# A change to a kernel

A Trainium2 kernel in raw Bass. Each change is traced through the code before it is run; then its result is given, and at the end why.

## The inputs

From the reference program:

~~~python
kernel_name = 'mk_gnn_preln_d1_gnn_r32_bc9a25'
~~~

The reference program's inputs, by name, type and shape:

~~~text
x: float32 [3125, 64]
src: int32 [53125]
dst: int32 [53125]
edge_attr_64: float32 [53125, 64]
L0_gnn_u: float32 [1, 16]
L0_gnn_W1a: float32 [128, 128]
L0_gnn_b1a: float32 [128]
L0_gnn_W1b: float32 [64, 128]
L0_gnn_b1b: float32 [64]
L0_gnn_W2a: float32 [128, 128]
L0_gnn_b2a: float32 [128]
L0_gnn_W2b: float32 [64, 128]
L0_gnn_b2b: float32 [64]
L0_gnn_Wr: float32 [64, 128]
L0_gnn_br: float32 [64]
~~~

## The kernel

This version passes the check below. Parts that the changes do not touch are left out, as marked.

~~~python
import math
from contextlib import ExitStack
import concourse.bass as bass
from concourse import mybir
ORDER = "OOOO" + "CO" * 8 + "O" * 7
TILE_A, TILE_B = 116, 115
def lane_edges(E):
    lanes, e = [], 0
    for kind in ORDER:
        for fill in (128,) * 16 if kind == "O" else (TILE_A, TILE_B) * 8:
            lanes += [e + p if p < fill and e + p < E else -1 for p in range(128)]
            e += fill
    assert e >= E
    return lanes
def gnn_layer(nc, x_chunks, x, src_cols, dst, dst_blocks, dst_cols, edges_T, w_early, w_late, out):
    f32, i32, bf16 = mybir.dt.float32, mybir.dt.int32, mybir.dt.bfloat16
    ALU, ACT, AX = mybir.AluOpType, mybir.ActivationFunctionType, mybir.AxisListType
    N, D = x.shape
    HID = 128
    EP = edges_T.shape[1]
    GE, BE, K = 1024, 512, 8
    NG, NBK, NP = EP // GE, EP // BE, EP // GE // 2
    E_REAL = 53125
    NB, BN = 25, 125
    NQ, PK = NB + 1, 2 * K
# ... lines 26 to 29 left out
    UNIT, UNITS = TILE_A + TILE_B, K // 2
    assert (UNIT + NB) // 2 <= 128
    O_PAIRS = [i for i in range(NP) if ORDER[i] == "O"]
    C_PAIRS = [i for i in range(NP) if ORDER[i] == "C"]
    O_GROUPS = [2 * i + v for i in O_PAIRS for v in (0, 1)]
    C_GROUPS = [2 * i + v for i in C_PAIRS for v in (0, 1)]
    BLOCK = [HB if kind == "O" else UNIT for kind in ORDER]
    LEAD = [26 if kind == "O" else 30 for kind in ORDER]
    EDGE0 = [2 * KW * sum(BLOCK[:i]) for i in range(NP + 1)]
# ... lines 39 to 46 left out
    MAGIC = 1.5 * 2 ** 23
    EPS = 1e-5
    PAIRS = [5, 5, 5, 2, 1, 1]
    NPH = len(PAIRS)
    CH = NPH
    STARTS = [sum(PAIRS[:ph]) for ph in range(NPH + 1)]
    assert STARTS[-1] == len(O_PAIRS)
    FIRST_GROUP = [2 * O_PAIRS[STARTS[ph]] for ph in range(NPH)] + [NG]
    END_GROUP = [2 * O_PAIRS[STARTS[ph + 1] - 1] + 2 for ph in range(NPH)] + [2 * C_PAIRS[-1] + 2]
    def expected(ph):
        edges = sum(min(E_REAL, EDGE0[i + 1]) - EDGE0[i] for i in O_PAIRS[STARTS[ph]:STARTS[ph + 1]])
        return edges / NB
    C = [math.ceil((expected(ph) + 4 * math.sqrt(expected(ph))) / 128) for ph in range(NPH)]
    ROOM = [32 * math.ceil((C[ph] * 128 - expected(ph) + 4.5 * math.sqrt(expected(ph))) / 32) for ph in range(NPH)]
    LEAST = [C[ph] * 128 - ROOM[ph] for ph in range(NPH)]
    assert all(0 < ROOM[ph] <= min(256, C[ph] * 128) for ph in range(NPH))
    BEGIN = [sum(C[:ph]) * NB * 128 for ph in range(NPH)]
    SLOTS = sum(C) * NB * 128
    SPILL = 2 * GE * max(PAIRS)
    RW, SW = HID + 16, HID + 2
    MARK, ONE, DEST = HID, HID + 1, HID + 2
    HW = DEST + 1
# ... lines 69 to 77 left out
    HR, PR = 2, 4
    MIDDLE = 127.5
    SCALE = 256
# ... lines 81 to 84 left out
    PAIRS_BEFORE_CLEAR = 2
# ... lines 86 to 89 left out
    RR = 4
# ... lines 91 to 93 left out
    for ph in sorted(range(NPH + 1), key=lambda ph: END_GROUP[ph] + AFTER_PHASE[ph]):
        m = min(512 // SW, TPR // TB[ph])
        for b0 in range(0, NB, m):
            sum_rounds.append(("sum", ph, b0, min(m, NB - b0)))
    tail_rounds = [v for v in sum_rounds if v[1] == NPH - 1]
# ... lines 99 to 101 left out
    def matmuls(v):
        kind, ph, b0, m = v
        return m * TB[ph] if kind == "sum" else 5
    ROUNDS_FROM, FULL_FROM, EARLY_SHARE, SHARE, C_SHARE, MOST = 7, 10, 10, 23, -8, 32
    FIRST_BAD = 4 + 2 * NPH
    rounds = []
    after = [[] for _ in range(NG)]
    queues = [[v for v in sum_rounds if v[1] != NPH - 1], node_rounds]
    def ready(v, g):
        kind, ph = v[:2]
        return kind != "sum" or g >= END_GROUP[ph] + AFTER_PHASE[ph]
    room = 0
    for g in range(NG):
        units = [("perm", C_GROUPS.index(g - 1), u, 0) for u in range(UNITS)] if g - 1 in C_GROUPS else []
# ... lines 116 to 118 left out
        if g % 2 == 0 and g // 2 + 1 in C_PAIRS:
            after[g].append(len(rounds))
            rounds.append(("ccount", C_PAIRS.index(g // 2 + 1), 0, 0))
        if g % 2 == 1 and g // 2 + 1 in C_PAIRS:
            after[g].append(len(rounds))
            rounds.append(("crank", C_PAIRS.index(g // 2 + 1), 0, 0))
# ... lines 125 to 127 left out
        for queue in queues:
            while queue and ready(queue[0], g) and room >= matmuls(queue[0]):
# ... lines 130 to 136 left out
    sum_no = {r: n for n, r in enumerate(r for r, v in enumerate(rounds) if v[0] == "sum")}
    perm_no = {r: n for n, r in enumerate(r for r, v in enumerate(rounds) if v[0] == "perm")}
    taken_by = [sum(v[0] != "perm" for v in rounds[:r + 1]) for r in range(len(rounds))]
    copied_by = [sum(v[0] == "perm" for v in rounds[:r + 1]) for r in range(len(rounds))]
    round_of = {n: r for r, n in sum_no.items()}
    first_round = [min(r for r, v in enumerate(rounds) if v[0] == "sum" and v[1] == ph) for ph in range(NPH + 1)]
    last_perm = [rounds.index(("perm", c, UNITS - 1, 0)) for c in range(len(C_GROUPS))]
    def last_touch(r):
        kind, ph, b0, m = rounds[r]
        return max([q for q in range(r) if rounds[q][0] == "sum" and rounds[q][2] < b0 + m and b0 < rounds[q][2] + rounds[q][3]],
                   default=None)
    with ExitStack() as ctx:
        def sb(name, shape, dt=f32):
            return ctx.enter_context(nc.sbuf_tensor(name, shape, dt))
        def sem(name):
# ... lines 152 to 158 stand in the diff
        bucket_row = sb("bucket_row", [128, NQ])
        all_rows = sb("all_rows", [128, 128], bf16)
        base = sb("base", [1, NPH, NQ])
        zeros = sb("zeros", [128, 4 * RW])
        warm = sb("warm", [1, 1])
        we_in = sb("we_in", [128, HID])
        wl = sb("wl", [128, 643])
        wc = sb("wc", [HID, HID])
# ... lines 167 to 194 left out
        eq_all = sb("eq", [128, 2, PK, NQ], bf16)
        twos_all = sb("twos", [128, 2, PK // 2, NQ], bf16)
        fours_all = sb("fours", [128, 2, PK // 4, NQ], bf16)
        slot_t = sb("slot_t", [128, PK, NQ])
        pos = sb("pos", [128, PK])
        pos_i = sb("pos_i", [128, PB, K], i32)
        region_fill = sb("region_fill", [1, NQ])
# ... lines 202 to 212 left out
        src_b = sb("src_b", [128, PK], bf16)
        bucket_bt = sb("bucket_bt", [128, NB, PK], bf16)
        eq_c = sb("eq_c", [128, NB, PK], bf16)
        picked = sb("picked", [128, NB, PK])
        wx = sb("wx", [128, 2, PK])
        slot_x = sb("slot_x", [128, 2, PK])
        dest_x = sb("dest_x", [128, 2, PK])
        slot_no = sb("slot_no", [128, 2, 128])
        unit_row = sb("unit_row", [128, K + 1, 2])
        unit_p = sb("unit_p", [128, 2])
        bucket_p = sb("bucket_p", [128, 1])
# ... lines 224 to 231 stand in the diff
        sbar = sb("sbar", [BN, 2, 3, HID])
        flat_pay2 = pay2[:].rearrange("p r u w -> p (r u w)")
        sbarT, zt, z1T = (flat_pay2[:, k * 6 * BN:(k + 1) * 6 * BN].rearrange("p (q n) -> p q n", q=2) for k in range(3))
        ot = xs
        slots_dram = nc.dram_tensor("slots_dram", (SLOTS + SPILL + 2 * GE, RW), f32, kind="Internal").ap()
        pairs_dram = nc.dram_tensor("pairs_dram", (C_SLOTS, 2 * RW), f32, kind="Internal").ap()
        proj_dram = nc.dram_tensor("proj_dram", (N, HID), f32, kind="Internal").ap()
        flat_rows = rows[:].rearrange("p r t w -> p (r t w)")
        NS = NB * (PK + 1)
        steps_a, steps_b = (flat_rows[0:UNITS * NB, k * NS:(k + 1) * NS].rearrange("p (b t) -> p b t", b=NB) for k in range(2))
        node_row = flat_rows[:, 0:NB * BN]
        s_row = flat_rows[:, NB * BN:NB * BN + SW]
        pg = flat_rows[:, 3400:3400 + HID]
        s_ea = flat_rows[:, 3600:3600 + HID]
        s_miss = flat_rows[0:1, 3800:3800 + 3 * BN]
        s_onehot = pay[:].rearrange("p u k w -> p (u k w)")[:, 0:NB * BN].rearrange("p (b i) -> p b i", b=NB)
# ... lines 248 to 254 stand in the diff
            hTt="h_transposed", hTe="hT_evacuated",
# ... lines 256 to 262 stand in the diff
            rec="reciprocal_counts", sb="mean_made", sT="mean_transposed", sTe="mean_T_evacuated", z="z_made", za="z_added", zr="z_relu",
            o="out_made", oe="out_added", out="out_stored", flag="flag_set")
        S = {k: sem(v) for k, v in names.items()}
        s_x = [sem(f"x_loaded_{part}") for part in range(len(X_PARTS))]
        s_xr, s_ones = sem("x_rows_loaded"), sem("hT_ones_loaded")
        s_w = [sem("early_weights_loaded"), sem("late_weights_loaded")]
        s_we = [sem(f"edge_weights_loaded_{u}") for u in range(WB)]
# ... lines 270 to 272 left out
        s_fill = [sem(f"regions_cleared_{ph}") for ph in range(NPH)]
# ... lines 274 to 290 left out
        def scatters_of(u, n):
            return 16 * sum(KT[O_GROUPS[a]] for a in range(u, n, PB))
# ... lines 293 to 301 left out
        parts_after = [sum(c < c1 for c, n in hT_parts) for c0, c1 in X_PARTS]
        ONES_EARLY = X_PARTS[0][1] * BN
        def hT_part_of(node):
            return sum(c * BN <= node for c, n in hT_parts)
# ... lines 306 to 316 left out
        def _(sp):
# ... lines 318 to 328 left out
            def load_dst(g):
                if g >= DB:
                    sp.wait_ge(S["oh"], KW * (g - DB + 1))
                sp.dma_start(dstb[node_half(g), g % DB // 2, :], dst[g * GE:(g + 1) * GE].rearrange("(o e) -> o e", o=1).to_broadcast((WS, GE))
                             ).then_inc(s_dst[g % DB], 16)
            def load_edge_weights(u):
                sp.dma_start(pw[rest_half(u), u, :, :], w_early[WS + 1:WS + 1 + D, :].unsqueeze(1).to_broadcast((D, KW, HID))).then_inc(s_we[u], 16)
            def clear(ph, piece):
# ... lines 337 to 339 left out
                sp.dma_start(per[b0:b1, LEAST[ph]:, :].rearrange("b (p t) w -> p b (t w)", t=2),
                             zeros[0:n, 0:2 * RW].unsqueeze(1).to_broadcast((n, b1 - b0, 2 * RW))).then_inc(s_fill[ph], 16)
            def clear_chunks(piece):
                b0, b1 = CLEAR_PIECES[piece]
                per = pairs_dram[C_BEGIN:C_BEGIN + NB * C_CAP, :].rearrange("(b s) w -> b s w", b=NB)
                sp.dma_start(per[b0:b1, C_LEAST:, :].rearrange("b (p t) w -> p b (t w)", t=2),
                             zeros[0:C_ROOM // 2, :].unsqueeze(1).to_broadcast((C_ROOM // 2, b1 - b0, 4 * RW))).then_inc(s_cfill, 16)
# ... lines 347 to 354 left out
            sp.dma_start(hT[D:D + 1, ONES_EARLY:N].rearrange("o (a p) -> o a p", p=BN),
                         ones_row[:, 0:BN].unsqueeze(1).to_broadcast((1, (N - ONES_EARLY) // BN, BN))).then_inc(s_ones, 16)
# ... lines 357 to 372 left out
            def load_round(r):
                kind, ph, b0, m = rounds[r]
                if kind != "sum":
# ... lines 376 to 379 left out
                elif r == first_round[ph]:
                    for u in range(PB):
                        sp.wait_ge(s_sc[u], scatters_of(u, 2 * STARTS[ph + 1]))
# ... lines 383 to 386 left out
            for g in range(3, NG):
# ... lines 388 to 390 left out
                for ph in range(1, NPH):
# ... lines 392 to 408 left out
            for upto, parts in zip(OUT_AT, OUT_PARTS):
                hi = tails[upto - 1][1] + tails[upto - 1][2]
                sp.wait_ge(S["oe"], upto)
                for p0, p1 in parts:
                    sp.dma_start(o_v[p0:p1, lo:hi, :], ot[p0:p1, lo:hi, :]).then_inc(S["out"], 16)
                lo = hi
            sp.wait_ge(S["out"], 16 * sum(len(parts) for parts in OUT_PARTS))
# ... lines 416 to 426 left out
        def _(pool):
            G = nc.gpsimd
            def count(t, pattern, first, down):
                return G.iota(t, pattern=pattern, base=first, channel_multiplier=down, allow_small_or_imprecise_dtypes=True)
            G.memset(ident[:], 0.0).then_inc(S["id"], 1)
# ... lines 432 to 436 left out
            pool.wait_ge(S["id"], 1)
            G.affine_select(out=ident[:], in_=ident[:], compare_op=ALU.not_equal, fill=1.0, base=0,
                            pattern=[[-1, 128]], channel_multiplier=1).then_inc(S["id"], 1)
            pool.wait_ge(S["id"], 2)
            G.memset(ones_row[:], 1.0).then_inc(S["ones"], 1)
            G.memset(hT[D:D + 1, 0:ONES_EARLY], 1.0).then_inc(S["ones"], 1)
            pool.wait_ge(S["ones"], 3)
# ... lines 444 to 458 stand in the diff
            count(marks[:], [[1, BN]], 1, 0).then_inc(S["const"], 1)
            count(slot_no[:], [[1, 2], [2, 128]], 0, 0)
            count(spare[:], [[128 * UNITS, CR], [128, UNITS]], 0, 1)
            count(unit_row[:], [[1, K + 1], [0, 2]], 0, 0)
            count(c_first[:], [[C_CAP, NB]], C_BEGIN, 0).then_inc(S["late"], 1)
            pool.wait_ge(S["pad"], 1)
            for g in range(NG):
                if g in C_GROUPS:
                    c = C_GROUPS.index(g)
# ... lines 468 to 475 left out
                n = O_GROUPS.index(g)
                u = n % PB
                if n == 2 * PAIRS_BEFORE_CLEAR:
                    pool.wait_ge(s_fill[0], 16 * len(CLEAR_PIECES))
                if n and n % 2 == 0 and n // 2 in STARTS:
                    pool.wait_ge(s_fill[STARTS.index(n // 2)], 16 * len(CLEAR_PIECES))
# ... lines 482 to 493 left out
            with pool.If(is_bad > 0):
                G.iota(node_row.rearrange("p (b i) -> p b i", b=NB), pattern=[[1, NB], [NB, BN]], base=0, channel_multiplier=0,
# ... lines 496 to 504 left out
        def _(dve):
            V = nc.vector
            done = [0]
            def link(ins):
                done[0] += 1
                ins.then_inc(S["v"], 1)
                dve.wait_ge(S["v"], done[0])
            def center(part):
                b0, b1 = X_PARTS[part]
                dve.wait_ge(s_x[part], 16 * len(HALVES))
                link(V.tensor_reduce(stat[:, 0, b0:b1], xs[:, b0:b1, :], axis=AX.X, op=ALU.add))
                link(V.tensor_scalar(stat[:, 0, b0:b1], stat[:, 0, b0:b1], 1.0 / D, None, ALU.mult))
                V.tensor_tensor(xc[:, b0:b1, :], xs[:, b0:b1, :], stat[:, 0, b0:b1].unsqueeze(2).to_broadcast((BN, b1 - b0, D)),
                                ALU.subtract).then_inc(S["xc"], 1)
            def variance(part):
                b0, b1 = X_PARTS[part]
                dve.wait_ge(S["sq"], part + 1)
                link(V.tensor_reduce(stat[:, 1, b0:b1], ot[:, b0:b1, :], axis=AX.X, op=ALU.add))
                V.tensor_scalar(stat[:, 1, b0:b1], stat[:, 1, b0:b1], 1.0 / D, EPS, ALU.mult, ALU.add).then_inc(S["var"], 1)
            def make_h(part):
# ... lines 525 to 528 left out
                V.tensor_tensor(h[:, b0:b1, :], xc[:, b0:b1, :], stat[:, 3, b0:b1].unsqueeze(2).to_broadcast((BN, b1 - b0, D)),
                                ALU.mult).then_inc(S["h"], 1)
# ... lines 531 to 539 left out
            link(V.tensor_scalar(lane[:, 0:RUNS[1], :], lane[:, 0:RUNS[1], :], 1.0 / PER_NODE, MAGIC, ALU.mult, ALU.add))
            link(V.tensor_scalar(lane[:, 0:RUNS[1], :], lane[:, 0:RUNS[1], :], -MAGIC, place[:], ALU.add, ALU.add))
            dve.wait_ge(s_src, 16)
            link(V.tensor_scalar(srci[:], src_in[:], 1.0 / NB, 0.5 / NB - 0.5, ALU.mult, ALU.add))
            make_h(0)
            link(V.tensor_scalar(srci[:], srci[:], MAGIC, -MAGIC, ALU.add, ALU.add))
            link(V.tensor_scalar(srci[:], srci[:], float(BN - 1), None, ALU.min))
            link(V.scalar_tensor_tensor(srcq[:], srci[:], -float(NB), src_in[:], ALU.mult, ALU.add))
            def ranks_a(j):
                i = O_PAIRS[j]
# ... lines 550 to 556 stand in the diff
                twos_two = twos.rearrange("p (m s) b -> p m s b", s=2)
                V.tensor_tensor(fours, twos_two[:, :, 0, :], twos_two[:, :, 1, :], ALU.add).then_inc(S["rc"], 1)
# ... lines 559 to 566 stand in the diff
                    u = n % PB
                    if n >= PB:
# ... lines 569 to 574 stand in the diff
                link(V.tensor_scalar(lane[:, RUNS[1]:NP, :], lane[:, RUNS[1]:NP, :], -MAGIC, place[:], ALU.add, ALU.add))
            def chunk_marks():
                dve.wait_ge(S["late"], 1)
                V.memset(pay2[:].rearrange("p r u (h w) -> p (r u h) w", w=RW)[:, :, HW:RW], 0.0)
# ... lines 579 to 585 stand in the diff
                link(V.scalar_tensor_tensor(unit_p[:, 0:1], bucket_p[:], -float(UNITS), place[:], ALU.mult, ALU.add))
                link(V.tensor_scalar(unit_p[:, 0:1], unit_p[:, 0:1], 2.0, None, ALU.mult))
                link(V.tensor_scalar(unit_p[:, 1:2], unit_p[:, 0:1], 1.0, None, ALU.add))
            def chunk_steps(q):
                UB = UNITS * NB
                units = unit_row[0:UB].rearrange("p u s -> p (u s)")[:, 0:PK + 1].unsqueeze(1).to_broadcast((UB, NB, PK + 1))
                buckets = bucket_row[0:UB, 0:NB].unsqueeze(2).to_broadcast((UB, NB, PK + 1))
                link(V.tensor_scalar(steps_a, units, unit_p[0:UB, q:q + 1], 2.0 - SCALE, ALU.is_equal, ALU.mult))
                V.tensor_scalar(steps_b, buckets, bucket_p[0:UB, :], float(SCALE), ALU.is_equal, ALU.mult)
                link(V.scalar_tensor_tensor(steps_a, buckets, bucket_p[0:UB, :], steps_a, ALU.is_gt, ALU.mult))
                link(V.scalar_tensor_tensor(steps_b, units, unit_p[0:UB, q:q + 1], steps_b, ALU.is_gt, ALU.mult))
                link(V.tensor_tensor(steps[:, q], steps_a, steps_b, ALU.add))
            def chunk_rows(r):
                kind, n, _, _ = rounds[r]
                i = C_PAIRS[n]
                link(V.tensor_copy(src_b[:], srcq[:, 2 * i:2 * i + 2, :].rearrange("p g k -> p (g k)")))
                V.tensor_tensor(eq_c[:], src_b[:].unsqueeze(1).to_broadcast((128, NB, PK)), bucket_bt[:], ALU.is_equal).then_inc(S["eqc"], 1)
            def unit_onehots(r):
# ... lines 604 to 607 left out
                if u == 0:
# ... lines 609 to 611 left out
                    V.tensor_scalar(hid[:, c % HR, :, DEST], dest_x[:, c // 2 % 2, K * (c % 2):K * (c % 2) + K], 1.0 / SCALE, MIDDLE / 2, ALU.mult, ALU.add
                                    ).then_inc(S["hm"], 1)
                for t in range(2):
                    k = K * (c % 2) + 2 * u + t
                    last = V.tensor_scalar(perm[:, n % PR, 256 * t:256 * t + 256], slot_no[0:TILE_A].rearrange("p h s -> p (h s)"),
                                           slot_x[0:TILE_A, c // 2 % 2, k:k + 1], None, ALU.is_equal)
                last.then_inc(S["ohp"], 1)
            def take_row_counts(r):
                dve.wait_ge(S["ag"], r + 1)
                V.tensor_scalar(rows_m[:], bank[0:UNITS * NB, 4 + r % 2, 0:2], 0.5 + 2.0 ** -10, MAGIC, ALU.mult, ALU.add).then_inc(S["tk"], 1)
                dve.wait_ge(S["tk"], taken_by[r])
                V.tensor_scalar(rows_b[:], rows_m[:].unsqueeze(2).to_broadcast((UNITS * NB, 2, 128)), -MAGIC, None, ALU.add).then_inc(S["rb"], 1)
            def take_chunk_ranks(r):
# ... lines 625 to 637 stand in the diff
                    dve.wait_ge(S["ak"], copied_by[r])
                    V.tensor_tensor(pos_c[:, c % CR, :], pay2[:, c % CR, :, DEST], spare[:, c % CR, :], ALU.max).then_inc(S["posc"], 1)
            def onehot(g):
                dve.wait_ge(s_dst[g % DB], 16 * (g // DB + 1))
                if g >= EB:
                    dve.wait_ge(S["H"], g - EB + 1)
                for a in range(-(-KT[g] * KW // K)):
                    p = node_half(g)
                    V.tensor_scalar(eo[p, g % EB, a * HB:(a + 1) * HB], dstb[p, g % DB // 2, a * HB:(a + 1) * HB], lane[p, g // 2, a:a + 1], None,
                                    ALU.is_equal).then_inc(S["oh"], 1)
            def hots(r):
# ... lines 649 to 653 left out
                if kind != "sum":
# ... lines 655 to 658 left out
                for t in range(m * TB[ph]):
                    last = V.tensor_scalar(oh2[:, r % 2, t, :], marks[:], rows[:, sum_no[r] % RR, t, MARK:ONE], None, ALU.is_equal)
                last.then_inc(S["oh2"], 1)
# ... lines 662 to 665 left out
            def take(r):
# ... lines 667 to 669 left out
                taken.add(r)
# ... lines 671 to 677 left out
                if kind == "sum":
                    if last_touch(r) is None:
# ... lines 680 to 682 left out
                    V.tensor_tensor(sums[:, b0:b0 + m, :], sums[:, b0:b0 + m, :], summed(r), ALU.add).then_inc(S["tk"], 1)
                elif kind == "h":
                    dve.wait_ge(s_xr, 16 * len(HALVES))
                    V.tensor_tensor(xr[:, b0:b0 + m, :], xr[:, b0:b0 + m, :], bank[0:BN, 4 + r % 2, 0:m * D].rearrange("p (b f) -> p b f", f=D),
                                    ALU.add).then_inc(S["tk"], 1)
                elif kind == "z":
                    V.tensor_scalar(zh[:, b0 * BN:(b0 + m) * BN], bank[:, 4 + r % 2, 0:m * BN], z_bias[:], None, ALU.add).then_inc(S["tk"], 1)
                else:
                    seen = bank[0:1, 4 + r % 2, 0:4 * NBK].rearrange("p (m a i v h) -> p m a v i h", m=2, a=2, v=2, h=2)
                    first = lane[0:1, :, :].rearrange("p i (h a) -> p a i h", a=2)
                    for a in range(2):
                        for v in range(2):
                            near = first[:, a]
                            V.tensor_tensor(beside[:, 0, v, a, :].rearrange("p (i h) -> p i h", h=2), seen[:, 0, a, v], near, ALU.subtract)
                            last = V.tensor_tensor(beside[:, 1, v, a, :].rearrange("p (i h) -> p i h", h=2), near, seen[:, 1, a, v], ALU.subtract)
                    last.then_inc(S["tk"], 1)
                    dve.wait_ge(S["tk"], taken_by[r])
                    link(V.tensor_reduce(beside_most[:], beside[:].rearrange("p m v a e -> p (m v) (a e)"), axis=AX.X, op=ALU.max))
                    link(V.tensor_tensor(beside_most[:], beside_most[:], beside_by[:], ALU.add))
                    link(V.tensor_reduce(bad[:, 0:1], beside_most[:], axis=AX.X, op=ALU.max))
                    link(V.tensor_scalar(bad[:, 0:1], bad[:, 0:1], 0.5, None, ALU.is_gt))
            def rounds_after(g):
                for r in after[g]:
                    hots(r)
                    if r >= 1:
                        take(r - 1)
                    if rounds[r][0] == "crank":
                        take(r)
# ... lines 711 to 718 stand in the diff
                V.tensor_scalar(bad[:, 3 + 2 * ph:4 + 2 * ph], bad[:, 3 + 2 * ph:4 + 2 * ph], LEAST[ph] - 0.5, None, ALU.is_lt
# ... lines 720 to 732 stand in the diff
                link(V.tensor_scalar(bad[:, 3 + 2 * CH:4 + 2 * CH], bad[:, 3 + 2 * CH:4 + 2 * CH], SCALE * (C_LEAST - 0.5), None, ALU.is_lt))
            def check_windows():
                dve.wait_ge(s_chk, 16)
                V.memset(beside_by[:, 0:1], float(1 - WS))
                V.memset(beside_by[:, 1:2], float(1 - 2 * WS))
                V.memset(beside_by[:, 2:3], 0.0)
                V.memset(beside_by[:, 3:4], float(WS))
                V.tensor_reduce(col_stat[:, 0, :], cols_in[:], axis=AX.X, op=ALU.max)
                V.tensor_reduce(col_stat[:, 1, :], cols_in[:], axis=AX.X, op=ALU.min).then_inc(S["bc"], 1)
            dve.wait_ge(S["const"], 2)
            ranks_a(0)
            onehot(0)
            for i in range(NP):
                j = O_PAIRS.index(i) if i in O_PAIRS else None
                if i == 0:
                    link(V.tensor_scalar(mark[:], srci[:], 1.0, None, ALU.add))
                    V.memset(zeros[:, 2 * RW:], 0.0).then_inc(S["zero"], 1)
                if j is not None:
# ... lines 751 to 760 left out
                    V.memset(sums[:], 0.0).then_inc(S["sz"], 1)
                    late_lanes()
                    chunk_marks()
                if i == 2:
                    check_windows()
                    chunk_steps(0)
                if i == 3:
# ... lines 768 to 783 stand in the diff
                    take(r - 1)
            hots(NT0)
            take(NT0 - 1)
            dve.wait_ge(S["tk"], taken_by[NT0 - 1])
            link(V.tensor_reduce(bad[:, FIRST_BAD + 1:FIRST_BAD + 2], bad[:, 2:FIRST_BAD + 1], axis=AX.X, op=ALU.max))
            V.tensor_reduce(stat[:, 0, 0:1], sums[:, :, MARK], axis=AX.X, op=ALU.min).then_inc(S["bc"], 1)
            def take_tail(q):
# ... lines 791 to 794 left out
                V.tensor_tensor(tot[:, q % 2, 0:m, :], sums[:, b0:b0 + m, :], summed(r), ALU.add).then_inc(S["tk"], 1)
# ... lines 796 to 799 left out
            def add_z(q):
# ... lines 801 to 805 left out
                V.tensor_tensor(zt[:, q % 2, 0:n], bank[:, 2 + q % 2, 0:n], zh[:, b0 * BN:b0 * BN + n], ALU.add).then_inc(S["za"], 1)
            def add_out(q):
                r, b0, m = tails[q]
                dve.wait_ge(S["o"], q + 1)
                V.tensor_tensor(ot[:, b0:b0 + m, :], bank[0:BN, q % 2, 0:m * D].rearrange("p (v f) -> p v f", f=D),
                                xr[:, b0:b0 + m, :], ALU.add).then_inc(S["oe"], 1)
# ... lines 812 to 832 left out
            with dve.If(is_bad > 0):
# ... lines 834 to 840 left out
                for half in range(2):
# ... lines 842 to 847 left out
                    for b in range(NB):
                        last = V.tensor_copy(sums[:, b, half * 64:half * 64 + 65], slow_acc(b))
                    last.then_inc(L["sums"], 1)
# ... lines 851 to 856 left out
                for b in range(NB):
# ... lines 858 to 862 left out
                    V.tensor_scalar(sbar[:, 0, 0, :], sums[:, b, 0:HID], cnt[:, 0, 0, 2:3], None, ALU.mult).then_inc(L["mean"], 1)
# ... lines 864 to 867 left out
                    V.tensor_tensor(zt[:, 0, 0:BN], bank[:, 2, 0:BN], zh[:, b * BN:(b + 1) * BN], ALU.add).then_inc(L["za"], 1)
                    dve.wait_ge(L["o"], b + 1)
                    V.tensor_tensor(ot[:, b, :], bank[0:BN, 3, 0:D], xr[:, b, :], ALU.add).then_inc(L["oe"], 1)
        @block.scalar
        def _(act):
            A = nc.scalar
# ... lines 874 to 896 left out
            def relu(g):
                act.wait_ge(S["H"], g + 1)
                b = 2 * (g % 2)
                if g in C_GROUPS:
                    c = C_GROUPS.index(g)
# ... lines 902 to 904 left out
                else:
                    n = O_GROUPS.index(g)
# ... lines 907 to 958 left out
            def mean(q):
# ... lines 960 to 963 left out
                for v in range(m):
                    last = A.activation(sbar[:, q % 2, v, :], tot[:, q % 2, v, 0:HID], ACT.Copy, scale=cnt[:, q % 2, v, 1:2])
                last.then_inc(S["sb"], 1)
# ... lines 967 to 1002 left out
        def _(pe):
            T = nc.tensor
            I = ident
            pe.wait_ge(S["id"], 2)
            def transpose_h(part):
                pe.wait_ge(S["h"], part + 1)
                for a in range(parts_after[part - 1] if part else 0, parts_after[part]):
# ... lines 1010 to 1012 left out
                    for v in range(n):
                        last = T.transpose(bank[0:D, 4 + a % 2, v * BN:(v + 1) * BN], h[:, b0 + v, :], I[0:BN, 0:BN])
                    last.then_inc(S["hTt"], 1)
            def project_windows(i):
# ... lines 1017 to 1019 left out
                    pe.wait_ge(S["hp"], 1)
                if i:
                    pe.wait_ge(S["pc"], 2 * i)
                if i == 1:
                    assert window(0, KW - 1) + 2 * WS <= ONES_EARLY
                    pe.wait_ge(s_ones, 16)
                for c in range(KW):
                    n0 = PAD_L + window(i, c)
# ... lines 1028 to 1037 stand in the diff
            transpose_h(0)
            pe.wait_ge(s_w[0], 16)
            project_windows(0)
            def count_on(out, lhsT, rhs):
                return T.matmul(out, lhsT, rhs, start=False, stop=True, skip_group_check=True)
            def ranks_before(j):
                eq, twos, fours = eq_all[:, j % 2], twos_all[:, j % 2], fours_all[:, j % 2]
                pe.wait_ge(S["rc"], j + 1)
                count_on(RANK, below[:], eq)
# ... lines 1047 to 1065 stand in the diff
                    pe.wait_ge(s_we[g], 16)
                pe.wait_ge(s_ea_in[u], 16 * (g // EB + 1))
                pe.wait_ge(S["pc"], g + 1)
                if g >= 2:
                    pe.wait_ge(S["rl"], g - 1)
                for k in range(KT[g]):
                    a = k // (K // KW)
                    if k % (K // KW) == 0:
                        pe.wait_ge(S["oh"], KW * g + a + 1)
                    last = T.matmul(bank[:, 2 * (g % 2) + k // 4, (k % 4) * HID:(k % 4 + 1) * HID], eo[:, u, k * 128:(k + 1) * 128],
                                    pw[:, g % WB, a, :], start=True, stop=True, skip_group_check=True)
                    if g == 0 and k == K // 2 - 1:
                        last.then_inc(S["H_half"], 1)
                last.then_inc(S["H"], 1)
            def sum_round(r):
# ... lines 1081 to 1088 left out
                if kind == "sum":
                    pe.wait_ge(S["oh2"], sum_no[r] + 1)
                    for v in range(m):
                        for t in range(TB[ph]):
                            n = v * TB[ph] + t
                            last = T.matmul(o[0:BN, v * SW:(v + 1) * SW], oh2[:, r % 2, n, :], rows[:, sum_no[r] % RR, n, 0:SW],
                                            start=(t == 0), stop=(t == TB[ph] - 1), skip_group_check=True)
                elif kind == "perm":
# ... lines 1097 to 1100 left out
                    for side in range(2):
                        for t, n in enumerate((TILE_A, TILE_B)):
                            last = T.matmul(o[:, side * HW:(side + 1) * HW], perm[0:n, perm_no[r] % PR, 256 * t + 128 * side:256 * t + 128 * side + 128],
                                            hid[0:n, c % HR, 2 * u + t, 0:HW], start=(t == 0), stop=(t == 1), skip_group_check=True)
                elif kind == "ccount":
                    pe.wait_ge(S["eqc"], ph + 1)
                    tiles = eq_c[:].rearrange("p b (u q t) -> p q t (b u)", q=2, t=2)
                    for q in range(2):
                        for t in range(2):
                            last = T.matmul(o[0:UNITS * NB, q:q + 1], tiles[:, q, t], all_rows[:, 0:1], start=(t == 0), stop=(t == 1),
# ... lines 1111 to 1120 stand in the diff
                    for q in range(2):
                        last = count_on(W, rows_b[:, q, :], steps[:, q])
                elif kind == "h":
                    for v in range(m):
                        last = T.matmul(o[0:BN, v * D:(v + 1) * D], hT_bucket[:, b0 + v, :], wrh_bias, start=True, stop=True,
                                        skip_group_check=True)
                elif kind == "z":
                    last = T.matmul(o[:, 0:m * BN].rearrange("p (b i) -> p b i", i=BN), w2a_h, hT_bucket[0:D, b0:b0 + m, :],
                                    start=True, stop=True, skip_group_check=True)
                else:
                    pe.wait_ge(S["bc"], 1)
                    for a in range(4):
                        last = T.transpose(o[0:1, a * NBK:(a + 1) * NBK], col_stat[:, a // 2, a % 2:a % 2 + 1], I[0:NBK, 0:NBK])
                last.then_inc(S["ag"], 1)
            ranks_before(0)
            for i in range(NP):
                j = O_PAIRS.index(i) if i in O_PAIRS else None
                for g in (2 * i, 2 * i + 1):
# ... lines 1139 to 1149 stand in the diff
                        project_windows(1)
                    if g == 5:
                        transpose_h(2)
                    if g == 6:
                        pe.wait_ge(s_w[1], 16)
                        pe.wait_ge(S["hTe"], len(hT_parts))
                        T.matmul(bank[:, 4, 0:HID], w1b, w2a_r, start=True, stop=True, skip_group_check=True)
                        T.matmul(bank[:, 4, 128:128 + D], w2b, wrz, start=True, stop=True, skip_group_check=True)
                        T.matmul(bank[:, 4, 192:193], w2a_r, b1b, start=True, stop=True, skip_group_check=True)
                        T.matmul(bank[0:1, 4, 320:320 + HID], b1b, w2a_r, start=True, stop=True, skip_group_check=True)
                        T.matmul(bank[0:D + 1, 4, 256:256 + D], b2b_last, wrz, start=True, stop=False, skip_group_check=True)
                        T.matmul(bank[0:D + 1, 4, 256:256 + D], I[D:D + 1, 0:D + 1], br, start=False, stop=True, skip_group_check=True).then_inc(S["wm"], 1)
# ... lines 1162 to 1168 left out
            def transposes(q):
# ... lines 1170 to 1175 left out
                for v in range(m):
                    last = T.transpose(bank[:, 7, v * BN:(v + 1) * BN], sbar[:, q % 2, v, :], I[0:BN, 0:BN])
                last.then_inc(S["sT"], 1)
# ... lines 1179 to 1186 left out
            def outs(q):
# ... lines 1188 to 1191 left out
                for v in range(m):
                    last = T.matmul(bank[0:BN, q % 2, v * D:(v + 1) * D], z1T[:, q % 2, v * BN:(v + 1) * BN], w2r[:], start=True, stop=True,
                                    skip_group_check=True)
                last.then_inc(S["o"], 1)
            for q in range(NJ + 3):
                if q < NJ:
                    sum_round(NT0 + q)
                if q == 0:
                    pe.wait_ge(S["bc"], 2)
                    pe.wait_ge(S["rkf"], NPH)
# ... lines 1202 to 1210 left out
            with pe.If(is_bad > 0):
# ... lines 1212 to 1216 left out
                for half in range(2):
                    def slow_tile(t, first):
                        pe.wait_ge(L["ea"], t * 16 + (half * NG * K * 16 + 16))
                        pe.wait_ge(L["pg"], t * 16 + (half * NG * K * 16 + 16))
                        T.matmul(bank[:, 0, 0:HID], s_ea[WS:128, :], pw[WS:128, 0, 0, :], start=True, stop=False, skip_group_check=True)
                        T.matmul(bank[:, 0, 0:HID], I[:], pg, start=False, stop=True, skip_group_check=True).then_inc(L["H"], 1)
                        pe.wait_ge(L["r"], t + (half * NG * K + 1))
                        pe.wait_ge(L["hot"], t + (half * NG * K + 1))
                        for b in range(NB):
                            last = T.matmul(slow_acc(b), s_onehot[:, b, :], s_row[:, half * 64:half * 64 + 65], start=(first and b % 7 == 0),
                                            stop=False, skip_group_check=True)
                        last.then_inc(L["use"], 1)
# ... lines 1229 to 1233 left out
                for b in range(NB):
# ... lines 1235 to 1238 left out
                    T.matmul(bank[:, 2, 0:BN], wc[:], sbarT[:, 0, 0:BN], start=True, stop=False, skip_group_check=True)
                    T.matmul(bank[:, 2, 0:BN], v_row[:], s_miss[:, 0:BN], start=False, stop=True, skip_group_check=True).then_inc(L["z"], 1)
                    pe.wait_ge(L["zr"], b + 1)
                    T.matmul(bank[0:BN, 3, 0:D], z1T[:, 0, 0:BN], w2r[:], start=True, stop=True).then_inc(L["o"], 1)
def kernel(**inputs):
# ... lines 1244 to 1249 left out
    N, D = x.shape
# ... lines 1251 to 1285 left out
~~~

## The check

Each version is built for the chip and then run in the instruction-level simulator with its race detector on. The run must end, and the outputs must be finite and agree with the reference within bounds. A version can fail by a data race, a semaphore race, a deadlock, NaN or inf, wrong values, a read of memory that it has not written, or a refusal by the build. The simulator fills memory that was never written with NaN and refuses most reads of bytes that still belong to an earlier tile. The race detector takes semaphore waits and drains, with what follows from them, as order. Queue order serves between TensorE's matmuls and transposes, except in the row-tile case below; on another engine it does not order a compute instruction's write after an earlier compute instruction's read, whatever the distance. It also counts as data races, when nothing orders them, two engines on one PSUM bank and 32-partition quadrant, reads included; two matmuls from different row tiles of one tiling mode into one bank and quadrant; and two Pool instructions in which different Q7 cores both read or both write the same 16 partitions, the cores being counted from each operand's start partition. A wait on an engine's compute instruction covers its earlier compute instructions. Most reads of SBUF or PSUM bytes last written under another tensor's name are refused, padding included.

## Change 1, to the kernel above

~~~diff
--- before.py
+++ after.py
@@ -152,7 +152,11 @@
             return ctx.enter_context(nc.semaphore(name))
         ident = sb("ident", [128, 128])
         below = sb("below", [128, 128], bf16)
-        not_below = sb("not_below", [128, 128], bf16)
+        two_rows = sb("two_rows", [33, 128], bf16)
+        row_carry = sb("row_carry", [33, NQ])
+        row_parts = sb("row_parts", [33, NQ], bf16)
+        c_carry = sb("c_carry", [33, NB])
+        c_parts = sb("c_parts", [33, NB], bf16)
         ones_row = sb("ones_row", [1, 128])
         place = sb("place", [128, 1])
         marks = sb("marks", [128, BN])
@@ -224,8 +228,7 @@
         steps = sb("steps", [UNITS * NB, 2, NB, PK + 1], bf16)
         rows_m = sb("rows_m", [UNITS * NB, 2])
         rows_b = sb("rows_b", [UNITS * NB, 2, 128], bf16)
-        c_first = sb("c_first", [1, NB])
-        c_row = sb("c_row", [1, NB])
+        c_first = sb("c_first", [33, NB])
         sums = sb("sums", [BN, NB, SW])
         tot = sb("tot", [BN, 2, 3, SW])
         cnt = sb("cnt", [BN, 2, 3, 4])
@@ -248,7 +251,8 @@
         dst_at = sb("dst_at", [128, 1], i32)
         dst_all = sb("dst_all", [128, NG * K], i32)
         bank = ctx.enter_context(nc.psum_tensor("bank", [128, 8, 512], f32))
-        RANK = bank[:, 6, 0:PK * NQ].rearrange("p (k b) -> p k b", b=NQ)
+        RANK_ALL = bank[:, 6, 0:(PK + 1) * NQ].rearrange("p (k b) -> p k b", b=NQ)
+        RANK = RANK_ALL[:, 0:PK, :]
         names = dict(
             hp="hT_margins_zeroed", sz="sums_zeroed", eqc="chunk_buckets_compared", rb="chunk_rows_counted", cw="chunk_rows_moved_on", hm="hidden_marks_set", ohp="unit_onehots_made", ak="unit_copied", posc="chunk_rows_ready", late="chunk_constants_made", zero="zeros_made", pad="row_ends_set", id="identity_made", const="constants_made", v="vector_step",
             xc="x_centered", sq="squares", var="variance_made", sd="deviation", rx="relu_of_centered", h="h_made",
@@ -256,7 +260,7 @@
             lane="lanes_made", ones="ones_row_set", pw="window_projected", pc="window_copied",
             wm="weights_combined", we="combined_evacuated",
             oh="onehot_made", H="hidden_made", rl="hidden_relu", H_half="first_half_hidden_made", rl_half="first_half_hidden_relu", pos="slots_ready",
-            rc="row_counts", rk="ranks_made", rs="ranks_read", rkd="ranks_moved_on", rkf="ranks_checked",
+            rc="row_counts", rk="ranks_made", rkd="ranks_moved_on", rkf="ranks_checked",
             bc="windows_checked", bt="check_transposed", ct="counts_transposed", bd="least_count",
             oh2="sum_onehot_made", ag="round_summed", tk="round_taken",
             xh="h_part_made", xhe="h_part_added", zh="z_h_made", zhe="z_h_evacuated",
@@ -444,15 +448,12 @@
             count(bucket_row[:], [[1, NQ]], 0, 0).then_inc(S["const"], 1)
             G.memset(all_rows[:], 1.0).then_inc(S["const"], 1)
             G.memset(below[:], 1.0)
-            G.memset(not_below[:], 1.0)
             for ph in range(NPH):
                 count(base[:, ph, 0:NB], [[C[ph] * 128, NB]], BEGIN[ph], 0)
             G.memset(base[:, :, NB:NQ], float(SLOTS + SPILL)).then_inc(S["id"], 1)
             pool.wait_ge(S["id"], 3)
             G.affine_select(out=below[:], in_=below[:], compare_op=ALU.is_gt, fill=0.0, base=0,
-                            pattern=[[1, 128]], channel_multiplier=-1)
-            G.affine_select(out=not_below[:], in_=not_below[:], compare_op=ALU.is_ge, fill=0.0, base=0,
-                            pattern=[[-1, 128]], channel_multiplier=1).then_inc(S["const"], 1)
+                            pattern=[[1, 128]], channel_multiplier=-1).then_inc(S["const"], 1)
             for n in range(1, len(RUNS) - 1):
                 last = lanes_from(n)
             last.then_inc(S["lane"], 1)
@@ -550,7 +551,7 @@
                 q = srcq[:, 2 * i:2 * i + 2, :].rearrange("p g k -> p (g k)")
                 eq, twos, fours = eq_all[:, j % 2], twos_all[:, j % 2], fours_all[:, j % 2]
                 if j >= 2:
-                    dve.wait_ge(S["rkd"], j - 1)
+                    dve.wait_ge(S["rk"], j - 1)
                 link(V.tensor_tensor(eq, q.unsqueeze(2).to_broadcast((128, PK, NQ)), bucket_row[:].unsqueeze(1).to_broadcast((128, PK, NQ)), ALU.is_equal))
                 eq_two = eq.rearrange("p (m s) b -> p m s b", s=2)
                 link(V.tensor_tensor(twos, eq_two[:, :, 0, :], eq_two[:, :, 1, :], ALU.add))
@@ -559,8 +560,8 @@
             def ranks_b(j):
                 i = O_PAIRS[j]
                 dve.wait_ge(S["rk"], j + 1)
-                V.tensor_tensor(slot_t[:], RANK, eq_all[:, j % 2], ALU.mult).then_inc(S["rs"], 1)
-                dve.wait_ge(S["rs"], j + 1)
+                link(V.tensor_tensor(slot_t[:], RANK, eq_all[:, j % 2], ALU.mult))
+                link(V.tensor_copy(row_carry[:], RANK_ALL[0:33, PK, :]))
                 link(V.tensor_reduce(pos[:], slot_t[:], axis=AX.X, op=ALU.add))
                 for v in (0, 1):
                     n = 2 * j + v
@@ -569,6 +570,19 @@
                         dve.wait_ge(s_sc[u], scatters_of(u, n))
                     V.tensor_copy(pay[:, u, :, MARK], mark[:, 2 * i + v, :])
                     V.tensor_copy(pos_i[:, u, :], pos[:, v * K:(v + 1) * K]).then_inc(S["pos"], 1)
+                if j == 0:
+                    link(V.memset(two_rows[:], 0.0))
+                    V.memset(two_rows[0:1, :], 1.0)
+                    V.memset(two_rows[32:33, :], 1.0)
+                if j == PAIRS_BEFORE_CLEAR - 1:
+                    check_first_ranks()
+                if j + 1 in STARTS:
+                    check_ranks(STARTS.index(j + 1) - 1)
+                else:
+                    split_row(row_parts, row_carry, 2 * SCALE, S["rkd"])
+            def split_row(parts, row, unit, ready):
+                link(V.tensor_scalar(parts[:], row[:], MAGIC * unit, -MAGIC * unit, ALU.add, ALU.add))
+                V.tensor_tensor(parts[32:33, :], row[32:33, :], parts[32:33, :], ALU.subtract).then_inc(ready, 1)
             def late_lanes():
                 dve.wait_ge(S["lane"], 2)
                 link(V.tensor_scalar(lane[:, RUNS[1]:NP, :], lane[:, RUNS[1]:NP, :], 1.0 / PER_NODE, MAGIC, ALU.mult, ALU.add))
@@ -579,7 +593,7 @@
                 V.memset(hid[:].rearrange("p r k w -> p (r k) w")[:, :, ONE:DEST], 1.0)
                 V.tensor_copy(bucket_bt[:], bucket_row[:, 0:NB].unsqueeze(2).to_broadcast((128, NB, PK)))
                 link(V.tensor_scalar(c_first[:], c_first[:], float(SCALE), None, ALU.mult))
-                V.tensor_copy(c_row[:], c_first[:])
+                split_row(c_parts, c_first, 2 * SCALE * SCALE, S["cw"])
                 V.tensor_scalar(slot_no[:], slot_no[:], -MIDDLE, None, ALU.add)
                 link(V.tensor_scalar(bucket_p[:], place[:], 1.0 / UNITS, 0.5 / UNITS - 0.5, ALU.mult, ALU.add))
                 link(V.tensor_scalar(bucket_p[:], bucket_p[:], MAGIC, -MAGIC, ALU.add, ALU.add))
@@ -625,13 +639,14 @@
                 kind, n, _, _ = rounds[r]
                 W = bank[:, 4 + r % 2, 0:NB * (PK + 1)].rearrange("p (b t) -> p b t", t=PK + 1)
                 dve.wait_ge(S["ag"], r + 1)
-                V.tensor_copy(c_row[:], W[0:1, :, PK]).then_inc(S["cw"], 1)
+                link(V.tensor_copy(c_carry[:], W[0:33, :, PK]))
                 V.scalar_tensor_tensor(picked[:], W[:, :, 0:PK], -MIDDLE, eq_c[:], ALU.add, ALU.mult).then_inc(S["tk"], 1)
                 dve.wait_ge(S["tk"], taken_by[r])
                 link(V.tensor_reduce(wx[:, 0, :], picked[:].rearrange("p b t -> p t b"), axis=AX.X, op=ALU.add))
                 link(V.tensor_scalar(wx[:, 1, :], wx[:, 0, :], MAGIC * SCALE, -MAGIC * SCALE, ALU.add, ALU.add))
                 link(V.tensor_tensor(slot_x[:, n % 2, :], wx[:, 0, :], wx[:, 1, :], ALU.subtract))
                 link(V.scalar_tensor_tensor(dest_x[:, n % 2, :], slot_x[:, n % 2, :], SCALE / 2.0, wx[:, 1, :], ALU.mult, ALU.add))
+                split_row(c_parts, c_carry, 2 * SCALE * SCALE, S["cw"])
             def take_unit(r):
                 g, c, u = unit_of(r)
                 if u == UNITS - 1:
@@ -711,8 +726,7 @@
                 if after[g] and rounds[after[g][-1]][0] in ("ccount", "perm"):
                     take(after[g][-1])
             def check_ranks(ph):
-                dve.wait_ge(S["rkd"], STARTS[ph + 1])
-                link(V.tensor_tensor(region_fill[:], RANK[0:1, 0, :], base[:, ph, :], ALU.subtract))
+                link(V.tensor_tensor(region_fill[:], row_carry[0:1, :], base[:, ph, :], ALU.subtract))
                 link(V.tensor_reduce(bad[:, 2 + 2 * ph:3 + 2 * ph], region_fill[:, 0:NB], axis=AX.X, op=ALU.max))
                 link(V.tensor_reduce(bad[:, 3 + 2 * ph:4 + 2 * ph], region_fill[:, 0:NB], axis=AX.X, op=ALU.min))
                 link(V.tensor_scalar(bad[:, 2 + 2 * ph:3 + 2 * ph], bad[:, 2 + 2 * ph:3 + 2 * ph], C[ph] * 128 + 0.5, None, ALU.is_gt))
@@ -720,13 +734,11 @@
                                 ).then_inc(S["rkf"], 1)
                 dve.wait_ge(S["rkf"], ph + 1)
             def check_first_ranks():
-                dve.wait_ge(S["rkd"], PAIRS_BEFORE_CLEAR)
-                link(V.tensor_tensor(region_fill[:], RANK[0:1, 0, :], base[:, 0, :], ALU.subtract))
+                link(V.tensor_tensor(region_fill[:], row_carry[0:1, :], base[:, 0, :], ALU.subtract))
                 link(V.tensor_reduce(bad[:, FIRST_BAD:FIRST_BAD + 1], region_fill[:, 0:NB], axis=AX.X, op=ALU.max))
                 link(V.tensor_scalar(bad[:, FIRST_BAD:FIRST_BAD + 1], bad[:, FIRST_BAD:FIRST_BAD + 1], LEAST[0] + 0.5, None, ALU.is_gt))
             def check_chunks():
-                dve.wait_ge(S["cw"], len(C_PAIRS))
-                link(V.tensor_tensor(region_fill[:, 0:NB], c_row[:], c_first[:], ALU.subtract))
+                link(V.tensor_tensor(region_fill[:, 0:NB], c_carry[0:1, :], c_first[0:1, :], ALU.subtract))
                 link(V.tensor_reduce(bad[:, 2 + 2 * CH:3 + 2 * CH], region_fill[:, 0:NB], axis=AX.X, op=ALU.max))
                 link(V.tensor_reduce(bad[:, 3 + 2 * CH:4 + 2 * CH], region_fill[:, 0:NB], axis=AX.X, op=ALU.min))
                 link(V.tensor_scalar(bad[:, 2 + 2 * CH:3 + 2 * CH], bad[:, 2 + 2 * CH:3 + 2 * CH], SCALE * (C_CAP + 0.5), None, ALU.is_gt))
@@ -768,16 +780,11 @@
                     chunk_steps(1)
                 rounds_after(2 * i)
                 if j is not None and j + 1 < len(O_PAIRS):
-                    if j + 1 in STARTS:
-                        check_ranks(STARTS.index(j + 1) - 1)
-                    if j + 1 == PAIRS_BEFORE_CLEAR:
-                        check_first_ranks()
                     ranks_a(j + 1)
                 if i + 1 < NP:
                     onehot(2 * i + 2)
                 rounds_after(2 * i + 1)
             check_chunks()
-            check_ranks(NPH - 1)
             for r in left_over:
                 hots(r)
                 if r >= 1:
@@ -1028,10 +1035,15 @@
                     last = T.matmul(bank[:, 7, c * HID:(c + 1) * HID], hT_all[:, n0:n0 + 2 * WS], we_in[0:D + 1, :], start=True, stop=True,
                                     skip_group_check=True)
                 last.then_inc(S["pw"], 1)
-            def ranks_from(ph):
-                if ph:
-                    pe.wait_ge(S["rkf"], ph)
-                T.matmul(RANK, ones_row[:], base[:, ph, :].unsqueeze(1).to_broadcast((1, PK, NQ)), start=True, stop=True, skip_group_check=True)
+            def ranks_from(j):
+                if j in STARTS:
+                    ph = STARTS.index(j)
+                    if ph:
+                        pe.wait_ge(S["rkf"], ph)
+                    T.matmul(RANK_ALL, ones_row[:], base[:, ph, :].unsqueeze(1).to_broadcast((1, PK + 1, NQ)), start=True, stop=True, skip_group_check=True)
+                else:
+                    pe.wait_ge(S["rkd"], j - sum(b <= j for b in STARTS[1:]))
+                    T.matmul(RANK_ALL, two_rows[:], row_parts[:].unsqueeze(1).to_broadcast((33, PK + 1, NQ)), start=True, stop=True, skip_group_check=True)
             pe.wait_ge(S["ones"], 3)
             pe.wait_ge(S["const"], 3)
             ranks_from(0)
@@ -1047,19 +1059,9 @@
                 count_on(RANK.rearrange("p (m s) b -> p m s b", s=2)[:, :, 1, :], all_rows[:], eq.rearrange("p (m s) b -> p m s b", s=2)[:, :, 0, :])
                 count_on(RANK.rearrange("p (f t s) b -> p f t s b", t=2, s=2)[:, :, 1, :, :], all_rows[:],
                          twos.rearrange("p (f t) b -> p f t b", t=2)[:, :, 0, :].unsqueeze(2).to_broadcast((128, PK // 4, 2, NQ)))
-                for f in range(PK // 4 - 1):
-                    last = count_on(RANK[:, 4 * f + 4:PK, :], all_rows[:], fours[:, f:f + 1, :].to_broadcast((128, PK - 4 * f - 4, NQ)))
+                for f in range(PK // 4):
+                    last = count_on(RANK_ALL[:, 4 * f + 4:PK + 1, :], all_rows[:], fours[:, f:f + 1, :].to_broadcast((128, PK - 4 * f - 3, NQ)))
                 last.then_inc(S["rk"], 1)
-            def ranks_on(j):
-                eq, twos, fours = eq_all[:, j % 2], twos_all[:, j % 2], fours_all[:, j % 2]
-                pe.wait_ge(S["rs"], j + 1)
-                count_on(RANK, not_below[:], eq)
-                count_on(RANK.rearrange("p (m s) b -> p m s b", s=2)[:, :, 0, :], all_rows[:], eq.rearrange("p (m s) b -> p m s b", s=2)[:, :, 1, :])
-                count_on(RANK.rearrange("p (f t s) b -> p f t s b", t=2, s=2)[:, :, 0, :, :], all_rows[:],
-                         twos.rearrange("p (f t) b -> p f t b", t=2)[:, :, 1, :].unsqueeze(2).to_broadcast((128, PK // 4, 2, NQ)))
-                for f in range(1, PK // 4):
-                    last = count_on(RANK[:, 0:4 * f, :], all_rows[:], fours[:, f:f + 1, :].to_broadcast((128, 4 * f, NQ)))
-                last.then_inc(S["rkd"], 1)
             def hidden(g):
                 u = g % EB
                 if g < WB:
@@ -1111,10 +1113,9 @@
                                             skip_group_check=True)
                 elif kind == "crank":
                     pe.wait_ge(S["rb"], ph + 1)
-                    if ph:
-                        pe.wait_ge(S["cw"], ph)
+                    pe.wait_ge(S["cw"], ph + 1)
                     W = o[:, 0:NB * (PK + 1)].rearrange("p (b t) -> p b t", t=PK + 1)
-                    T.matmul(W, ones_row[:], c_row[:].unsqueeze(2).to_broadcast((1, NB, PK + 1)), start=True, stop=True, skip_group_check=True)
+                    T.matmul(W, two_rows[:], c_parts[:].unsqueeze(2).to_broadcast((33, NB, PK + 1)), start=True, stop=True, skip_group_check=True)
                     count_on(W[:, :, 0:PK], below[:], eq_c[:])
                     count_on(W[:, :, 0:PK].rearrange("p b (u t) -> p b u t", t=2)[:, :, :, 1], all_rows[:],
                              eq_c[:].rearrange("p b (u t) -> p b u t", t=2)[:, :, :, 0])
@@ -1139,11 +1140,8 @@
                     hidden(g)
                     if g % 2 == 0 and 0 < i < NP - 1:
                         project_windows(i + 1)
-                    if g % 2 == 0 and j is not None:
-                        ranks_on(j)
                     if g % 2 == 1 and j is not None and j + 1 < len(O_PAIRS):
-                        if j + 1 in STARTS:
-                            ranks_from(STARTS.index(j + 1))
+                        ranks_from(j + 1)
                         ranks_before(j + 1)
                     if g == 1:
                         transpose_h(1)
~~~

### Trace

**1. The hunks in order.**
- a. `not_below` goes. New SBUF tensors: `two_rows` [33,128] bf16, `row_carry` [33,26], `row_parts` [33,26] bf16, `c_carry` [33,25], `c_parts` [33,25] bf16.
- b. `c_first` grows from [1,25] to [33,25]; `c_row` goes.
- c. `RANK_ALL` covers 17×26 columns of PSUM bank 6; `RANK` is its first 16 rows.
- d. Semaphore `rs` goes.
- e. Pool loses two `not_below` instructions; the `const` increment moves to the `below` select.
- f. `ranks_a` waits on `rk` instead of `rkd`.
- g. `ranks_b` copies `row_carry`, sets `two_rows`, runs the checks and `split_row` (increments `rkd`).
- h. `chunk_marks` splits `c_first` into `c_parts` (increments `cw`).
- i. `take_chunk_ranks` copies `c_carry` and splits it at the end (`cw`).
- j. The checks read `row_carry` and `c_carry` and lose their `rkd` and `cw` waits.
- k. The check calls leave the main DVE loop.
- l. `ranks_from(j)` restarts bank 6 for every pair.
- m. The `fours` loop gains a trip and column 16; `ranks_on` goes, with its `rs` wait and `rkd` increment.
- n. `crank` waits `cw >= ph + 1` and reads `two_rows`, `c_parts`.
- o. The PE loop calls `ranks_from(j + 1)` for every pair.

**2. Shapes and legality.** 17×26 = 442 fp32 columns fit one 512-column bank, as the Trainium skill (PSUM — Partial Sum Buffer) requires of a matmul output. `two_rows` and the parts are both bf16 with K = 33 from partition 0. In `split_row` the two SBUF inputs of `tensor_tensor` both start at partition 32, one quadrant. `count(c_first[:], ..., 0)` has channel multiplier 0, so all 33 rows are written alike. For f = 3 the output is `RANK_ALL[:, 16:17, :]` and the broadcast count is 16−12−3 = 1. SBUF growth is under 1 KiB per partition.

**3. Are the split values exact in bf16?** STARTS = [0,5,10,15,17,18,19]. A five-pair phase holds about 10240/25 ≈ 410 edges per bucket, so C ≈ 4,4,4,2,1,1 or slightly more. SLOTS is near 51200 to 54400, SPILL = 10240, and the largest carry stays near 66700. Rounding to multiples of 512 gives at most about 131 units, within 8 bits. The remainder is an integer within ±256, also exact. Row 0 keeps the high part and row 32 becomes the low part; `two_rows` adds those two rows and multiplies rows 1..31, finite copies, by zero. The chunk carry uses unit 131072; it is a multiple of 256 if the removed pair terms cancel, leaving ±256 units. `C_BEGIN` and `C_CAP` are left out, so the high part's range is not formed.

**4. `rkd` and `rkf` counts.** `split_row` runs in `ranks_b(j)` when j+1 is not in STARTS.
- j+1 = 1: wait `rkd >= 1 − 0`, met by `ranks_b(0)`.
- j+1 = 6: wait 6−1 = 5; increments come from j = 0,1,2,3,5, five in all.
- j+1 = 16: wait 16−3 = 13; j = 0..15 less 4, 9, 14 gives 13.
- j+1 = 5, 10, 15, 17, 18: wait `rkf >= ph`, from `check_ranks(ph−1)` in `ranks_b(j)`.
- j = 18: 19 is in STARTS, so `check_ranks(5)` gives the sixth `rkf`, meeting `pe.wait_ge(S["rkf"], NPH)`.

The counts agree on every trip.

**5. Bank 6 between engines.** DVE reads it in the two linked instructions after `rk >= j + 1`. The restarting matmul waits on `rkd` or `rkf`, both raised later in the same `ranks_b`. `start=True` clears the bits of the bank and writes all 442 columns, so the `count_on` matmuls accumulate on fresh values. `eq_all[:, j % 2]` is last read by PE in `ranks_before(j−2)`, which `rk >= j − 1` covers, and by DVE in the linked `slot_t` product.

**6. `two_rows`.** The zero memset is linked, so the two row memsets follow it. PE first reads after `rkd >= 1`, raised by a later DVE instruction, and a wait covers earlier ones. The first `crank` follows `ranks_from(1)` on PE.

**7. Rewrites of `row_carry` and `row_parts`.** Where `split_row` runs, the last DVE read of `row_carry` is the unlinked `rkd` instruction of `ranks_b(j)`. The next write is in `ranks_b(j+1)`, after `rk >= j + 2`, which PE raises after waiting for that `rkd`. The `slot_t` link also lies between. `row_parts` is rewritten after the same `rk` wait, which covers the PE read. In `split_row` the subtract reads `parts` after a link. `region_fill` and `bad` keep linked sequences.

**8. `cw` and `c_parts`.** `chunk_marks` gives 1, and take n gives n+2. `crank` ph waits ph+1: ph = 0 needs 1, ph = 7 needs 8, from take 6. `c_parts` is rewritten after `dve.wait_ge(S["ag"], r + 1)`, which covers the PE read in that round. `c_first` is scaled under a link before the split. In `check_chunks`, `c_carry` was written by a linked copy. Its next write follows `ag` of a round that waited on the `cw` of its last reader. The bank read precedes the `tk` instruction, so bank reuse is covered.

**9. Does DVE wait on PE while PE waits on DVE?** PE runs `hidden(2i+1)`, then `ranks_from(j+1)`, which needs `ranks_b(j)`. The call to `ranks_b` lies in the left-out lines after `if j is not None:`, ahead of `rounds_after(2 * i)`. The old `ranks_on(j)` needed `rs` from that same function earlier, after `hidden(2i)`. The new wait needs the end of `ranks_b`, past `s_sc[u]`. Those waits start at n ≥ PB and refer to scatters of earlier groups in slot u, whose `relu` needs `hidden` calls already issued. DVE passed those waits at that point before, without needing `ranks_from(j+1)`. For the last pair of a run of O pairs, `ranks_a(j+1)` is also issued in iteration i. No cycle forms on the printed lines.

**10. The moved `const` increment.** The count is unchanged. The select on `below` follows `pool.wait_ge(S["id"], 3)`, which covers its memset and `base`. PE waits `const >= 3` before `ranks_from(0)`, a rank-one fp32 matmul now 442 wide.

**11. Values.** Column 16 receives the base plus `fours[0..3]` summed over all rows, the pair's full count per bucket, equal on every partition. This is what `ranks_on` left in column 0. `check_first_ranks` at j = 1 sees two pairs, as `rkd >= 2` did. The `crank` restart delivers high plus low, the former `c_row`.

**12. Weighing.** No race, count mismatch or cycle was found. The riskiest new access is the `start=True` restart of bank 6 against the DVE reads, closed by `pe.wait_ge(S["rkd"], j - sum(...))` and the `rkf` wait. The remaining doubts are the unformed range of the chunk split and the 33-partition operands at build. The forecast is a pass.

Verdict before the run: it passes the check (chance of passing: 77 in 100).

### Result

The version passed the check. It also gave the right result on a Trainium2 chip.

## Why change 1 passed

A near version failed with a data race:

~~~text
RaceCondition: Serialization hazard (Pool instruction with Q7 core 2 writing SBUF partitions 32-47 then Pool instruction with Q7 core 0 writing SBUF partitions 32-47): the earlier instruction is Pool instruction #23 and engine Pool is only synchronized with Pool instructions through #22 when the current instruction issues; two Q7 cores both reading, or both writing, the same 16 SBUF partitions at the same time can corrupt data and hang the Pool engine (seen on trn2 hardware). Make the Pool engine wait for the earlier instruction's completion before it issues the current one.
Earlier instruction:
[cut]
~~~

From that version to this one:

~~~diff
--- before.py
+++ after.py
@@ -449,5 +449,4 @@
             G.memset(all_rows[:], 1.0).then_inc(S["const"], 1)
             G.memset(below[:], 1.0)
-            G.memset(two_rows[:], 0.0)
             for ph in range(NPH):
                 count(base[:, ph, 0:NB], [[C[ph] * 128, NB]], BEGIN[ph], 0)
@@ -455,7 +454,5 @@
             pool.wait_ge(S["id"], 3)
             G.affine_select(out=below[:], in_=below[:], compare_op=ALU.is_gt, fill=0.0, base=0,
-                            pattern=[[1, 128]], channel_multiplier=-1)
-            G.memset(two_rows[0:1, :], 1.0)
-            G.memset(two_rows[32:33, :], 1.0).then_inc(S["const"], 1)
+                            pattern=[[1, 128]], channel_multiplier=-1).then_inc(S["const"], 1)
             for n in range(1, len(RUNS) - 1):
                 last = lanes_from(n)
@@ -574,4 +571,8 @@
                     V.tensor_copy(pay[:, u, :, MARK], mark[:, 2 * i + v, :])
                     V.tensor_copy(pos_i[:, u, :], pos[:, v * K:(v + 1) * K]).then_inc(S["pos"], 1)
+                if j == 0:
+                    link(V.memset(two_rows[:], 0.0))
+                    V.memset(two_rows[0:1, :], 1.0)
+                    V.memset(two_rows[32:33, :], 1.0)
                 if j == PAIRS_BEFORE_CLEAR - 1:
                     check_first_ranks()
~~~

The fragile place is the setup of `two_rows`, whose second row of ones lies at partition 32. The near version wrote it on Pool with `G.memset(two_rows[32:33, :], 1.0)`. Q7 cores are counted from an operand's start partition, so core 0 wrote that row, the later half of the message's pair.

The earlier half, Pool instruction #23, has core 2 on partitions 32-47. The message is cut, but it is likely the `affine_select` on `below`, which covers 128 partitions from 0. It is the first instruction after `pool.wait_ge(S["id"], 3)`, which fits "synchronized ... through #22", and no wait followed it. If so, the two tensors differ and share only the partition group. `two_rows[0:1, :]` starts at 0 and stays with core 0, as in the select.

The deciding rule comes from the message: two cores must not both write the same 16 partitions without a wait. The Trainium skill (GPSIMD Engine Reference) adds that consecutive Pool instructions are no barrier between cores.

This version keeps the select but writes all of `two_rows` on VectorE. `link(V.memset(two_rows[:], 0.0))` orders the zeros before the two row writes. TensorE first reads after `rkd` reaches 1, which a later VectorE instruction raises. The enlarged `c_first` is still written on Pool, but from partition 0, so core 2 owns partition 32, as it does for `slot_no`.

The trace in hindsight. Steps 4 to 8 decided it: the `rkd`, `rkf` and `cw` counts recount correctly, and step 6 closes the `two_rows` writes. The trace never applied the Q7 core rule to the 33-partition `c_first`.

Step 3 is off: "near 51200 to 54400" is exactly 16×25×128 = 51200. "Near 66700" and "about 131 units" overshoot: the top base is 61440 (120 units) and `slots_dram` ends at 63488 (124 units). Its conclusion stands.

Step 9 placed the `ranks_b` call in left-out lines. Step 3 guessed that the chunk carry is a multiple of 256. The pass and the chip run settle both, the unformed chunk range and the 33-partition operands, for these inputs.

To carry over. When a change adds or widens a Pool write, note its start partition and count the Q7 cores from there. If it or another Pool write to the same 16 partitions starts off partition 0, check that a Pool wait or an explicit Pool drain separates the two, whichever tensor they belong to.
